# A change to a kernel

A Trainium2 kernel in raw Bass. Each change is traced through the code before it is run; then its result is given, and at the end why.

## The inputs

From the reference program:

~~~python
kernel_name = 'mk_cond_seq_d2_seqx_r4_d72e26'
~~~

The reference program's inputs, by name, type and shape:

~~~text
x: float32 [32, 256, 256]
cond_2048: float32 [32, 512]
mask_BxS_ff1: float32 [32, 256]
mask_BxS_ik0: int32 [32, 256]
L0_cond_norm_w: float32 [256]
L0_cond_norm_b: float32 [256]
L0_cond_q_w: float32 [256, 256]
L0_cond_q_b: float32 [256]
L0_cond_k_w: float32 [256, 256]
L0_cond_k_b: float32 [256]
L0_cond_v_w: float32 [256, 256]
L0_cond_v_b: float32 [256]
L0_cond_emb_w: float32 [512, 512]
L0_cond_emb_b: float32 [512]
L0_cond_sb_norm_w: float32 [256]
L0_cond_sb_norm_b: float32 [256]
L0_cond_out_w: float32 [256, 256]
L0_cond_out_b: float32 [256]
L1_cond_norm_scale: float32 [256]
L1_cond_norm_bias: float32 [256]
L1_cond_Wq: float32 [256, 256]
L1_cond_bq: float32 [256]
L1_cond_Wk: float32 [256, 256]
L1_cond_bk: float32 [256]
L1_cond_Wv: float32 [256, 256]
L1_cond_bv: float32 [256]
L1_cond_film_emb_W: float32 [512, 512]
L1_cond_film_emb_b: float32 [512]
L1_cond_film_norm_scale: float32 [256]
L1_cond_film_norm_bias: float32 [256]
L1_cond_film_out_W: float32 [256, 256]
L1_cond_film_out_b: float32 [256]
~~~

## The kernel

This version passes the check below. Parts that the changes do not touch are left out, as marked.

~~~python
from contextlib import ExitStack
import numpy as np
import concourse.bass as bass
from concourse import mybir
F32 = mybir.dt.float32
F32R = mybir.dt.float32r
I32 = mybir.dt.int32
ALU = mybir.AluOpType
ACT = mybir.ActivationFunctionType
AX = mybir.AxisListType
B = 32
T = 256
D = 256
# ... lines 14 to 24 left out
    "R1.6 S3.7 S2.0 S2.1 R1.7 S2.2 S2.3 S2.4 S2.5 S2.6 S2.7 S1.0 S1.1 S1.2 S1.3 S1.4 S1.5 S1.6 S1.7"
).split()
LOADS = (4, 2, 1, 5)
SHIFTS, MASKS = slice(3, 128, 32), slice(7, 128, 32)
TURNS = B + 5
# ... lines 30 to 35 stand in the diff
    return 16 * copies * (n // ring + 1)
def stage(t, i, lag):
    s = 8 * t + i - lag
    return s // 8, s % 8
def places():
    place, had, count, b = {}, {}, {"R": 0, "S": 0}, 0
    order = [(kind, *stage(t, int(i), LAG_M if kind == "R" else LAG_S)) for t in range(B) for kind, i in UNITS]
# ... lines 43 to 45 left out
    for kind, n, j in order:
        if not ok(n):
            continue
        count[kind] += 1
        if count["S"] == 0:
            b = 1 if count["R"] % 2 else 2
        elif kind == "S" and count["R"] == 8 * B:
            b = 0 if b == 1 else 1
        else:
            b = (b + 1) % 3
        place[kind, n, j] = b, had.get(b)
        had[b] = kind, n, j
    return place, had
# ... lines 59 to 64 stand in the diff
            return scope.enter_context(nc.sbuf_tensor("sb_" + name, shape, dt))
        def sem(name):
            return ctx.enter_context(nc.semaphore(name))
        psT = [ctx.enter_context(nc.psum_tensor(f"psT{i}", [128, 1024], F32)) for i in range(2)]
        psMM = ctx.enter_context(nc.psum_tensor("psM", [128, 1024], F32))
# ... lines 70 to 73 left out
        psX = ctx.enter_context(nc.psum_tensor("psX", [128, 512], F32))
        Woh = [sb(f"Woh{l}", [128, 2, D]) for l in range(2)]
        Wol = [sb(f"Wol{l}", [128, 2, D]) for l in range(2)]
        W0h, W0l = sb("W0h", [128, 3, 2, D]), sb("W0l", [128, 3, 2, D])
        W1h, W1l = sb("W1h", [128, 3, 2, D]), sb("W1l", [128, 3, 2, D])
        with ExitStack() as first:
            heads_of = [[sb(f"{c}s{i}", [128, 8, T], scope=first) for c in "QK"] for i in range(RING)]
            Qs, Ks = ([pair[w] for pair in heads_of] for w in range(2))
        later = [sb(f"v{i}", [128, 2, T]) for i in range(8 * RING)]
        Vp = [sb(f"Vp{i}", [128, 2, H, 17]) for i in range(RING)]
        ident = sb("ident", [128, 128])
        xt = [sb(f"xt{i}", [128, 2, D]) for i in range(2)]
        xn = sb("xn", [128, 2, D])
        xT = sb("xT", [128, 2, T])
        xT2 = sb("xT2", [128, 2, T])
        qp = [sb(f"qp{i}", [128, 2, 2, T]) for i in range(2)]
        yT = [sb(f"yT{i}", [128, 4, T]) for i in range(2)]
        yr = sb("yr", [128, 2, D])
        Yn = [sb(f"Yn{i}", [128, 4, 2, 2, 32]) for i in range(2)]
        rb = sb("rb", [128, 5, D])
        ob0, qb1, vb1, ob1 = (rb[:, r:r + 1, :].to_broadcast([128, 2, D]) for r in range(1, 5))
        vb = sb("vb", [128, 2, D])
# ... lines 96 to 102 left out
        rs = sb("rs", [128, 4])
        nm = sb("nm", [128, 4])
        rd = sb("rd", [128, H])
        rd2 = sb("rd2", [128, 4, 8])
        xT1 = [xT[:, :, :], xT2[:, :, :]]
# ... lines 108 to 122 left out
        xTl = [sb(f"xTl{i}", [128, 2, T]) for i in range(2)]
        with ExitStack() as first:
            EW = sb("EW", [128, 2, 4, 2 * D], scope=first)
        with ExitStack() as first:
            P = [sb(f"P{i}", [128, 1024], scope=first) for i in range(4)]
        last = [sb(f"w{i}", [128, 2, T]) for i in range(8)]
        with ExitStack() as first:
            W0 = sb("W0", [128, 3, 2, D], scope=first)
            W1 = sb("W1", [128, 3, 2, D], scope=first)
            Wo = [sb(f"Wo{l}", [128, 2, D], scope=first) for l in range(2)]
            cond_sb = sb("cond", [B, 2 * D], scope=first)
            tc = sb("tc", [128, 4, B], scope=first)
            fr, ones = (sb(n, [32, 2, T], scope=first) for n in ("fr", "ones"))
            sc = sb("sc", [128, 2, 2, B], scope=first)
            ev = sb("ev", [128, 2, 4, B], scope=first)
            es = sb("es", [128, 2, 2 * D], scope=first)
            sum4 = sb("sum4", [128, B], scope=first)
            mrow, mr2, mr3, keep = (sb(f"m{i}", [B, T], scope=first) for i in range(4))
            irow = sb("irow", [B, T], I32, scope=first)
# ... lines 142 to 147 stand in the diff
            return units.pop(0)
        y0 = [unit() for _ in range(3)]
        xr = [unit() for _ in range(3)]
        xb = [unit() for _ in range(2)]
        ub, th = ([[unit() for _ in range(2)], None] for _ in range(2))
# ... lines 153 to 161 left out
        R = [psT[0][:, 0:512], psT[0][:, 512:1024], psT[1][:, 0:512], psT[1][:, 512:1024],
             psM[0][:, :], psM[1][:, :], psY[:, :], psX[:, :]]
        r_qt, r_kt, r_o1, r_f1, r_k, r_tr = (R[b].rearrange("p (k t) -> p k t", k=2) for b in (2, 3, 4, 5, 6, 7))
        r_o0, r_kv = r_f1, r_k
        r_last = (R[7][:, 0:D], R[3][:, 0:D])
        r_qv = psT[0][:, :].rearrange("p (i w t) -> p i w t", i=2, w=2)
        Wqvh, Wqvl = (w[:, 0:3:2, :, :].rearrange("p w k n -> p k w n") for w in (W1h, W1l))
        apart = {("q", 0): R[0], ("k", 0): R[1], ("v", 0): R[2], ("q", 1): R[0], ("v", 1): R[1]}
        def home(what, n):
            return apart.get((what, n), psX[:, :])
        s_ld = [sem(f"s_ld{i}") for i in range(4)]
# ... lines 173 to 178 stand in the diff
        s_vm, s_vb, s_v = sem("s_vm"), sem("s_vb"), sem("s_v")
        s_sm, s_mx, s_cx, s_ct, s_cs = (sem(f"s_{n}") for n in ("sm", "mx", "cx", "ct", "cs"))
        s_cin = [sem(f"s_cin{i}") for i in range(2)]
        s_sT, s_ex, s_pv, s_ye, s_yt, s_yd, s_yr, s_y = (
            sem(f"s_{n}") for n in ("sT", "ex", "pv", "ye", "yt", "yd", "yr", "y"))
        s_yo = [sem(f"s_yo{i}") for i in range(2)]
        p_ve, p_pe, p_act, p_pool, p_mneg, p_film = (
            sem(f"p_{n}") for n in ("ve", "pe", "act", "pool", "mneg", "film"))
        p_fill, p_vb, s_cond = sem("p_fill"), sem("p_vb"), sem("s_cond")
        p_sum, p_zero = sem("p_sum"), sem("p_zero")
        s_md = sem("s_md")
        e_y0 = [sem(f"e_y0{i}") for i in range(3)]
        e_xr = [sem(f"e_xr{i}") for i in range(3)]
        e_kr = [sem(f"e_kr{i}") for i in range(2)]
        e_out = [sem(f"e_out{i}") for i in range(7)]
        (e_f0, e_f1, e_o0, e_o1, e_tr, e_k, e_qv, e_kt, e_qt, e_kv, e_y) = (
            sem(f"e_{n}") for n in ("f0", "f1", "o0", "o1", "tr", "k", "qv", "kt", "qt", "kv", "y"))
        (e_u0, e_u1, e_t0, e_t1, e_xn, e_xT, e_ke, e_kn, e_vk, e_qe, e_yn) = (
            sem(f"e_{n}") for n in ("u0", "u1", "t0", "t1", "xn", "xT", "ke", "kn", "vk", "qe", "yn"))
        (e_h0, e_h1, e_x1, e_st0, e_st1, e_xl, e_dq, e_mk, e_mq, e_bd, e_ken, e_yd, e_ob) = (
            sem(f"e_{n}") for n in ("h0", "h1", "x1", "st0", "st1", "xl", "dq", "mk", "mq", "bd", "ken", "yd",
                                    "ob"))
        e_hlast = sem("e_hlast")
        e_xb, e_xo, e_rs0, e_rs1, e_qs = (sem(f"e_{n}") for n in ("xb", "xo", "rs0", "rs1", "qs"))
        e_hh0, e_hh1, e_hl0, e_hl1, e_kd, e_kb, s_wo = (
            sem(n) for n in ("e_hh0", "e_hh1", "e_hl0", "e_hl1", "e_kd", "e_kb", "s_wo"))
# ... lines 205 to 212 left out
        def _(sp):
            def xload(n):
                sp.dma_start(xt[n % 2][:, :, :], x[n].rearrange("(k p) d -> p k d", p=128)).then_inc(s_x[n % 2], 16)
            def filled(i):
                for w, tile in enumerate((Qs[i], Ks[i])):
                    sp.dma_start(tile[3:128:4, :, :], ones[:, w:w + 1, :].to_broadcast([32, 8, T])).then_inc(p_fill, 16)
            xload(0)
# ... lines 220 to 226 left out
            xload(1)
            sp.dma_start(W0[:, 2, :, :], weights[:, 0, 2]).then_inc(s_lw[2], 16)
            sp.dma_start(rb[:, 0, :], rows[0:1, :].to_broadcast([128, D])).then_inc(s_ld[1], 16)
# ... lines 230 to 238 left out
            def others():
                sp.dma_start(W1[:, :, :, :], weights[:, 1, 0:3]).then_inc(s_ld[3], 16)
                sp.dma_start(diag[:, :], diag_d).then_inc(s_ld[3], 16)
                sp.dma_start(rb[:, 1:5, :], rows[1:5].rearrange("(a r) n -> a r n", a=1).to_broadcast([128, 4, D]))\
# ... lines 243 to 247 left out
            def parts(n, w):
# ... lines 249 to 251 left out
                if w:
                    for o in range(2):
                        sp.dma_start(dst[64 * o + 7:64 * o + 64:32, :, :],
                                     md[n].rearrange("c (a t) -> c a t", a=1).to_broadcast([2, 8, T])).then_inc(b, 16)
                else:
                    sp.dma_start(dst[SHIFTS, :, :], zero[:, :]).then_inc(b, 16)
                sp.wait_ge(s_hi, 2 * n + w + 1)
                for r in ((0, 2), (0, 1))[w]:
# ... lines 260 to 265 stand in the diff
            def ystore(n):
                sp.wait_ge(s_y, n + 1)
                sp.dma_start(yd[n], Yn[n % 2][:, :, :, :, :].rearrange("p a i k c -> p (a i k c)")).then_inc(s_yo[n % 2], 16)
            def load(n):
                if n >= 3:
                    sp.wait_ge(e_xb, n - 2)
                sp.dma_start(xr[n % 3], x[n].rearrange("(k p) d -> p k d", p=128)).then_inc(e_xr[n % 3], 16)
            def yload(n):
# ... lines 274 to 276 left out
                by_block = yd[n].rearrange("(b s) (a e) -> a s b e", s=32, a=4)
                tile = y0[n % 3].rearrange("p k t -> p (k t)").rearrange("p (b e) -> p b e", b=4)
                for q in range(4):
                    sp.dma_start(tile[32 * q:32 * q + 32, :, :], by_block[q]).then_inc(e_y0[n % 3], 16)
            def key_mask(n):
                if n >= 2:
                    sp.wait_ge(e_mk, n - 1)
                sp.dma_start(kr[n % 2][:, 0, :], nd[n:n + 1, :].to_broadcast([128, T])).then_inc(e_kr[n % 2], 16)
            def second(t):
# ... lines 286 to 292 left out
                        sp.wait_ge(e_ob, B + i)
                        sp.dma_start(out[B - 1, 128 * i:128 * i + 128, :], x1[(B - 1) % 7][:, i, :])\
                            .then_inc(e_out[(B - 1) % 7], 16)
                elif ok(t - 6):
                    n = t - 6
# ... lines 298 to 308 stand in the diff
                    parts(t, 0)
                if ok(t - 2):
# ... lines 311 to 316 stand in the diff
                    others()
                if t == 2:
                    sp.wait_ge(s_md, 32)
                if t == B:
                    for n in range(3):
# ... lines 322 to 335 left out
        def _(g):
# ... lines 337 to 339 left out
            def xnorm(n):
                g.wait_ge(s_st, 4 * n + 4)
                if n >= 1:
                    g.wait_ge(s_xn, n)
                k = slice(0, 2)
                g.tensor_scalar(ve[:, k], mv[:, k, 1], EPS, None, ALU.add).then_inc(s_rs, 1)
                g.wait_ge(s_rs, 3 * n + 1)
                g.tensor_tensor(rs[:, k], ve[:, k], ph[:, :], ALU.pow).then_inc(s_rs, 1)
                g.tensor_scalar(nm[:, k], mv[:, k, 0], -1.0, 0.0, ALU.mult, ALU.add).then_inc(s_rs, 1)
# ... lines 349 to 360 stand in the diff
                    g.wait_ge(s_y, n)
                k = slice(2, 4)
                g.tensor_scalar(ve[:, k], mv[:, k, 1], EPS, None, ALU.add).then_inc(s_yr, 1)
                g.wait_ge(s_yr, 3 * n + 1)
                g.tensor_tensor(rs[:, k], ve[:, k], ph[:, :], ALU.pow).then_inc(s_yr, 1)
                g.tensor_scalar(nm[:, k], mv[:, k, 0], -1.0, 0.0, ALU.mult, ALU.add).then_inc(s_yr, 1)
# ... lines 367 to 369 left out
                for k in range(2):
                    ins = g.tensor_scalar(Yn[n % 2][:, :, :, k, :].rearrange("p a i c -> p i a c"),
                                          yr[:, k, :].rearrange("p (i a c) -> p i a c", i=2, a=4),
                                          nm[:, 2 + k:3 + k], rs[:, 2 + k:3 + k], ALU.add, ALU.mult)
                ins.then_inc(s_y, 1)
            def split(n, w):
                g.wait_ge(s_qf, 2 * n + w + 1)
                g.tensor_scalar(qp[w][:, 0, :, :].bitcast(F32R), qp[w][:, 1, :, :], 1.0, 0.0, ALU.mult, ALU.add)\
                    .then_inc(s_hi, 1)
                g.wait_ge(s_hi, 2 * n + w + 1)
                g.tensor_tensor(qp[w][:, 1, :, :].bitcast(F32R), qp[w][:, 1, :, :], qp[w][:, 0, :, :], ALU.subtract)\
                    .then_inc(s_lo, 1)
            def csplit(n):
# ... lines 383 to 387 left out
                g.tensor_scalar(hi.bitcast(F32R), c, 1.0, 0.0, ALU.mult, ALU.add).then_inc(s_cx, 1)
                g.wait_ge(s_cx, 2 * n + 1)
                g.tensor_tensor(lo.bitcast(F32R), c, hi, ALU.subtract).then_inc(s_cx, 1)
            def vmask(n):
                if n == 0:
                    g.wait_ge(p_act, 1)
                g.wait_ge(s_vb, n + 1)
                if n >= RING:
                    g.wait_ge(s_pv, 4 * (n - RING) + 4)
                for k in range(2):
                    ins = g.tensor_scalar(Vp[n % RING][:, k, :, 0:16], vb[:, k, :].rearrange("p (h d) -> p h d", d=DH),
                                          mT[:, k, n:n + 1], 1.0, ALU.mult, ALU.mult)
                ins.then_inc(s_v, 1)
            g.wait_ge(p_pool, 2)
            xnorm(0)
# ... lines 403 to 406 left out
            def xb_(n):
# ... lines 408 to 412 left out
                g.tensor_tensor(xb[n % 2], xr[n % 3], ob0, ALU.add).then_inc(e_xb, 1)
            def rs_(n, l, used):
# ... lines 415 to 418 left out
                g.tensor_scalar(ve[:, k], mv[:, k, 1], EPS, None, ALU.add).then_inc(e_rs[l], 1)
                g.wait_ge(e_rs[l], 4 * n + 1)
                g.tensor_tensor(rs[:, k], ve[:, k], ph[:, :], ALU.pow).then_inc(e_rs[l], 1)
                g.wait_ge(e_rs[l], 4 * n + 2)
                g.tensor_tensor(ve[:, k], mv[:, k, 0], rs[:, k], ALU.mult).then_inc(e_rs[l], 1)
                g.wait_ge(e_rs[l], 4 * n + 3)
                g.tensor_scalar(nm[:, k], ve[:, k], -1.0, None, ALU.mult).then_inc(e_rs[l], 1)
            def last_rs(i):
# ... lines 427 to 429 left out
                g.tensor_scalar(ve[:, k], mv[:, k, 1], EPS, None, ALU.add).then_inc(e_rs1, 1)
                g.wait_ge(e_rs1, 4 * n + 2 * i + 1)
                g.tensor_tensor(rs[:, k], ve[:, k], ph[:, i:i + 1], ALU.pow).then_inc(e_rs1, 1)
            def xo_(n):
                g.wait_ge(e_xn, n + 1)
                g.tensor_tensor(x1[n % 7], x1[n % 7], ob1, ALU.add).then_inc(e_xo, 1)
            def kb_(n):
# ... lines 437 to 439 left out
                g.tensor_tensor(kb[:, 0, :], kx[:, :], bq[:, 4:6], ALU.add).then_inc(e_kb, 1)
                g.wait_ge(e_kb, 2 * n + 1)
                g.tensor_tensor(kb[:, 1, :], bq[:, 4:6], kb[:, 0, :], ALU.subtract).then_inc(e_kb, 1)
            def ken_(n):
# ... lines 444 to 446 left out
                for i in range(2):
                    ins = g.tensor_scalar(ken[:, i, :], ke[:, i, :], kd2[:, i:i + 1], 1.0, ALU.mult, ALU.mult)
                ins.then_inc(e_ken, 1)
            def hl_(n):
# ... lines 451 to 453 left out
                g.tensor_tensor(hl[1][n % 2].bitcast(F32R), hb[1][n % 2], hh[1][n % 2], ALU.subtract).then_inc(e_hl1, 1)
            def qs_(n):
                g.wait_ge(e_mq, n + 1)
                q4 = tq[n % 2].rearrange("p k (h d) -> p (k h) d", d=DH)
                g.tensor_tensor(q4, q4, qm[:, :].rearrange("p (h a) -> p h a", a=1).to_broadcast([128, 2 * H, DH]),
                                ALU.add).then_inc(e_qs, 1)
            def second(t):
# ... lines 461 to 468 left out
                    xo_(t - 1)
                if ok(t - 2):
                    ken_(t - 2)
                if ok(t - 5):
                    hl_(t - 5)
# ... lines 474 to 490 stand in the diff
            csplit(B - 1)
            g.wait_ge(s_sT, 8 * (B - 3))
            xb_(0)
            ynorm(B - 4)
            rs_(0, 0, e_xn)
# ... lines 496 to 533 left out
        def _(a):
            a.wait_ge(s_ld[0], 16 * LOADS[0])
            a.activation(ones[:, :, :].bitcast(F32R), fr[:, :, :], ACT.Identity)
            a.wait_ge(p_pe, 1)
            for k, dst in enumerate((mT, kT)):
                ins = a.activation(dst[:, :, :], psX[:, 2 * B * k:2 * B * k + 2 * B].rearrange("p (k b) -> p k b", k=2),
                                   ACT.Identity)
# ... lines 541 to 545 left out
                if G >= 4:
                    a.wait_ge(s_pv, (G - 4) // 2 + 1)
                a.activation(P[G % 4][:, :], pairs[place["S", n, g][0]][:, :], ACT.Exp).then_inc(s_ex, 1)
            def exps(t, i):
                n, g = stage(t, i, LAG_S)
# ... lines 551 to 561 stand in the diff
                    a.wait_ge(s_in[w][(n - 1) % RING], landed(n - 1, RING, (4, 5)[w]))
                for o in range(2):
                    ins = a.activation(qp[w][:, 1, o, :], home("qk"[w], n)[:, T * o:T * o + T], ACT.Identity,
                                       bias=bq[:, 2 * w + o:2 * w + o + 1])
                ins.then_inc(s_qf, 1)
            def cturned(n):
# ... lines 568 to 570 left out
                a.activation(ct[:, :].bitcast(F32R), psY[0:64, 0:128], ACT.Identity).then_inc(s_cs, 1)
            def yturn(n, half):
                a.wait_ge(s_pv, 4 * n + 2 * half + 2)
                if n >= 2:
                    a.wait_ge(s_yt, 2 * n - 2)
                a.activation(yT[n % 2][:, 2 * half:2 * half + 2, :], psY[:, :].rearrange("p (g t) -> p g t", g=2),
                             ACT.Identity).then_inc(s_ye, 1)
            def u_(n, l, src):
# ... lines 579 to 583 left out
                for d in range(2):
                    ins = a.activation(ub[l][n % 2][:, d, :], src[:, d, :], ACT.Identity,
# ... lines 586 to 589 left out
                if n >= 2:
                    a.wait_ge(e_h[l], n - 1)
                a.activation(th[l][n % 2], ub[l][n % 2], ACT.Tanh).then_inc(e_t[l], 1)
            def xn_(n):
                a.wait_ge(e_rs0, 4 * n + 4)
# ... lines 595 to 601 stand in the diff
                ins.then_inc(e_xn, 1)
            def yn_(n):
                a.wait_ge(e_rs1, 4 * n + 4)
                if n >= 2:
                    a.wait_ge(e_f1, n - 1)
                for i in range(2):
                    ins = a.activation(yn[n % 2][:, i, :], yr[:, i, :], ACT.Identity, bias=nm[:, 2 + i:3 + i],
                                       scale=rs[:, 2 + i:3 + i])
                ins.then_inc(e_yn, 1)
            def xT_(n):
# ... lines 612 to 615 left out
                a.activation(xT1[n % 2].bitcast(F32R), r_tr, ACT.Identity).then_inc(e_xT, 1)
# ... lines 617 to 624 left out
            def vk_(n):
# ... lines 626 to 628 left out
                for i in range(2):
                    ins = a.activation(vk[n % 2][:, i, :], r_qv[:, i, 1, :], ACT.Identity, scale=kT[:, i, n:n + 1])
                ins.then_inc(e_vk, 1)
            def hh_(n, l):
# ... lines 633 to 635 left out
                a.activation(hh[l][n % 2].bitcast(F32R), hb[l][n % 2], ACT.Identity).then_inc(e_hh[l], 1)
# ... lines 637 to 641 left out
            def kn_(n):
# ... lines 643 to 645 left out
                a.activation(kn[n % 2], r_kt, ACT.Identity).then_inc(e_kn, 1)
# ... lines 647 to 672 left out
            def last_u(d):
                a.wait_ge(e_f1, B)
                a.wait_ge(e_h1, B - 2)
                a.activation(ub[1][last][:, d, :], r_f1[:, d, :], ACT.Identity, bias=FB[:, 1, d, B - 1:B],
# ... lines 677 to 681 left out
            def last_hh(d):
                a.wait_ge(e_h1, B + d)
                a.wait_ge(e_o1, B - 2)
                a.activation(hh[1][last][:, d, :].bitcast(F32R), hb[1][last][:, d, :], ACT.Identity)\
                    .then_inc(e_hh1, 1)
            def biases(w):
                a.wait_ge(p_pe, 2 + w)
                a.wait_ge(s_ld[1], 16 * LOADS[1])
                for c in range(2 * w, 2 * w + 2):
                    ins = a.activation(bq[:, c:c + 1], psM[w][:, c % 2:c % 2 + 1], ACT.Identity, bias=col[:, 0, 4 + c:5 + c])
                ins.then_inc(p_act, 1)
                a.wait_ge(p_act, 2 + w)
            def embedded(l):
                a.wait_ge(p_pe, 6 + l)
                a.activation(es[:, l, :], psT[0][:, 512 * l:512 * l + 512], ACT.Identity).then_inc(p_act, 1)
            def gathered():
                a.wait_ge(p_pe, 9)
                a.activation(ev[:, :, :, :], psT[0][:, 0:8 * B].rearrange("p (l o b) -> p l o b", l=2, o=4), ACT.Identity)
                for o in range(2):
                    a.activation(bq[:, 4 + o:5 + o], psT[0][:, 256 + o:257 + o], ACT.Identity,
                                 bias=col[:, 1, 6 + o:7 + o])
                    ins = a.activation(bq[:, 6 + o:7 + o], psT[0][:, 258 + o:259 + o], ACT.Identity,
                                       bias=col[:, 1, 16 + o:17 + o])
                ins.then_inc(p_act, 1)
            for t in range(B):
# ... lines 707 to 715 left out
                if ok(t - 4):
                    yturn(t - 4, 0)
# ... lines 718 to 727 left out
                if ok(t - 4):
                    yturn(t - 4, 1)
# ... lines 730 to 743 left out
            yturn(B - 4, 0)
            exponents(B - 4, 7)
            exponents(B - 3, 0)
            yturn(B - 4, 1)
# ... lines 748 to 752 left out
            yturn(B - 3, 0)
# ... lines 754 to 758 left out
            yturn(B - 3, 1)
# ... lines 760 to 765 left out
            yturn(B - 2, 0)
# ... lines 767 to 776 left out
            yturn(B - 2, 1)
# ... lines 778 to 782 left out
            yturn(B - 1, 0)
# ... lines 784 to 789 left out
            yturn(B - 1, 1)
# ... lines 791 to 840 left out
        def _(v):
            def stats(n, k):
                if k == 0:
                    v.wait_ge(s_x[n % 2], landed(n, 2))
                    if n >= 1:
                        v.wait_ge(s_xn, n)
                v.bn_stats(st[:, k, :], xt[n % 2][:, k, :]).then_inc(s_st, 1)
                v.wait_ge(s_st, 4 * n + 2 * k + 1)
                v.bn_aggr(mv[:, k, :], st[:, k, :]).then_inc(s_st, 1)
            v.memset(psY[:, T:2 * T], 0.0).then_inc(p_zero, 1)
            stats(0, 0)
            stats(0, 1)
# ... lines 853 to 855 left out
            v.tensor_scalar(keep[:, :], mr3[:, :], -1.0, 1.0, ALU.mult, ALU.add).then_inc(p_mneg, 1)
            v.wait_ge(p_mneg, 2)
            v.tensor_scalar(mr3[:, :], mr3[:, :], NEG, None, ALU.mult).then_inc(p_mneg, 1)
            v.tensor_scalar(mr2[:, :], mrow[:, :], -1.0, 1.0, ALU.mult, ALU.add).then_inc(p_ve, 1)
            v.wait_ge(p_ve, 1)
            v.tensor_scalar(mr2[:, :], mr2[:, :], -1000000.0, None, ALU.mult).then_inc(p_ve, 1)
# ... lines 862 to 864 left out
            v.tensor_tensor(mp[:, 1, :].bitcast(F32R), mr2[:, :], mp[:, 0, :], ALU.subtract).then_inc(p_ve, 1)
            def first_weight(n):
                v.wait_ge(s_lw[n], 16)
                for k in range(2):
                    ins = v.tensor_scalar(W0h[:, n, k, :].bitcast(F32R), W[0][n][:, k, :], col[:, 0, k:k + 1], None,
                                          ALU.mult)
                ins.then_inc(s_w0, 1)
                v.wait_ge(s_w0, 2 * n + 1)
                for k in range(2):
                    ins = v.scalar_tensor_tensor(W0l[:, n, k, :].bitcast(F32R), W[0][n][:, k, :], col[:, 0, k:k + 1],
                                                 W0h[:, n, k, :], ALU.mult, ALU.subtract)
# ... lines 876 to 878 left out
            def film(m):
                if m < 2:
                    v.wait_ge(p_act, 7)
                    for d in range(2):
                        v.tensor_scalar(sc[:, m, d, :], ev[:, m, d, :], col[:, m, 8 + d:9 + d], 1.0, ALU.add, ALU.add)\
                            .then_inc(p_film, 1)
                elif m < 6:
                    l, d = divmod(m - 2, 2)
                    v.wait_ge(p_film, 6)
                    v.tensor_scalar(FA[:, l, d, :], sc[:, l, d, :], col[:, l, 12 + d:13 + d], 0.5, ALU.mult, ALU.mult)\
                        .then_inc(p_film, 1)
                    v.scalar_tensor_tensor(FB[:, l, d, :], sc[:, l, d, :], col[:, l, 14 + d:15 + d], ev[:, l, 2 + d, :],
                                           ALU.mult, ALU.add).then_inc(p_film, 1)
                elif m < 8:
                    v.wait_ge(p_film, 14)
                    for d in range(2):
                        v.tensor_scalar(FB[:, m - 6, d, :], FB[:, m - 6, d, :], col[:, m - 6, 10 + d:11 + d], 0.5, ALU.add,
                                        ALU.mult).then_inc(p_film, 1)
# ... lines 897 to 901 left out
            def second_weight(n, part, k):
                if part == 0:
                    v.tensor_scalar(W1h[:, n, k, :].bitcast(F32R), W[1][n][:, k, :], col[:, 1, k:k + 1], None, ALU.mult)\
                        .then_inc(s_w1, 1)
                else:
                    v.wait_ge(s_w1, 4 * n + 2)
                    v.scalar_tensor_tensor(W1l[:, n, k, :].bitcast(F32R), W[1][n][:, k, :], col[:, 1, k:k + 1],
                                           W1h[:, n, k, :], ALU.mult, ALU.subtract).then_inc(s_w1, 1)
            def out_weight(l, m):
                if m == 0:
                    v.tensor_copy(Woh[l][:, :, :].bitcast(F32R), Wo[l][:, :, :]).then_inc(s_wo, 1)
                else:
                    v.wait_ge(s_wo, 3 * l + 1)
                    v.tensor_tensor(Wol[l][:, m - 1, :].bitcast(F32R), Wo[l][:, m - 1, :], Woh[l][:, m - 1, :],
                                    ALU.subtract).then_inc(s_wo, 1)
            def for_later(m):
                if m < 10:
                    film(m)
                elif m < 22:
                    second_weight((m - 10) // 4, (m - 10) // 2 % 2, m % 2)
                elif m < 28:
# ... lines 923 to 927 left out
                scores = pairs[place["R", n, j][0]][:, :].rearrange("p (k t) -> p k t", k=4)
                v.tensor_reduce(cm[n % 2][:, 4 * j:4 * j + 4], scores, AX.X, ALU.max, negate=True).then_inc(s_mx, 1)
            def xlow(n):
                v.wait_ge(s_xT, n + 1)
                if n >= 1:
# ... lines 933 to 938 stand in the diff
                    v.wait_ge(p_vb, 1)
                else:
                    v.wait_ge(s_v, n)
                v.tensor_tensor(vb[:, :, :], home("v", n).rearrange("p (k d) -> p k d", k=2),
                                rb[:, 0:1, :].to_broadcast([128, 2, D]), ALU.add).then_inc(s_vb, 1)
            def divide(n, k):
                v.wait_ge(s_yt, 2 * n + k + 1)
                if n >= 1:
                    v.wait_ge(s_y, n)
                ps = psY[:, :].rearrange("p (h d) -> p h d", d=32)
                v.reciprocal(rd[:, :], ps[:, :, 16]).then_inc(s_yd, 1)
                v.wait_ge(s_yd, 8 * n + 4 * k + 1)
                v.tensor_tensor(yr[:, k, :].rearrange("p (h d) -> p h d", d=DH), ps[:, :, 0:16],
                                rd[:, :].rearrange("p (h a) -> p h a", a=1).to_broadcast([128, H, DH]),
                                ALU.mult).then_inc(s_yd, 1)
# ... lines 954 to 965 left out
            def h_(n, l):
# ... lines 967 to 969 left out
                v.scalar_tensor_tensor(hb[l][n % 2], th[l][n % 2], 1.0, ub[l][n % 2], ALU.add, ALU.mult)\
                    .then_inc(e_h[l], 1)
            def x1_(n):
# ... lines 973 to 976 left out
                v.tensor_tensor(x1[n % 7], r_o0, xb[n % 2], ALU.add).then_inc(e_x1, 1)
# ... lines 978 to 995 left out
            def xl_(n):
# ... lines 997 to 1000 left out
                v.tensor_tensor(xTl[n % 2][:, :, :].bitcast(F32R), r_tr, xT1[n % 2], ALU.subtract).then_inc(e_xl, 1)
            def dk_(n):
# ... lines 1003 to 1006 left out
                for i in range(2):
                    ins = v.tensor_tensor_reduce(km[:, i, :], r_k[:, i, :], kr[n % 2][:, 0, :], 1.0, 2.0 * NEG, ALU.add,
# ... lines 1009 to 1015 left out
            def bd_(n):
# ... lines 1017 to 1019 left out
                for f in range(2):
                    ins = v.scalar_tensor_tensor(BD[:, 2 * (n % 2) + f, 0:128], r_kv[:, f, 0:128], bq[:, 6 + f:7 + f],
                                                 diag[:, :], ALU.add, ALU.mult)
                ins.then_inc(e_bd, 1)
            def yd_(n):
# ... lines 1025 to 1032 left out
                v.tensor_tensor(yr[:, :, :].rearrange("p i (f h e) -> p (i f) h e", f=2, e=DH),
                                ps[:, :, 0:128].rearrange("p c (h e) -> p c h e", e=DH),
                                rd2[:, :, :].rearrange("p c (h a) -> p c h a", a=1).to_broadcast([128, 4, 8, DH]),
                                ALU.mult).then_inc(e_yd, 1)
            def hl_(n):
# ... lines 1038 to 1040 left out
                v.tensor_tensor(hl[0][n % 2].bitcast(F32R), hb[0][n % 2], hh[0][n % 2], ALU.subtract).then_inc(e_hl0, 1)
            def ob_(n):
                v.wait_ge(e_o1, n + 1)
                v.wait_ge(e_xo, n + 1)
                v.tensor_tensor(x1[n % 7], r_o1, x1[n % 7], ALU.add).then_inc(e_ob, 1)
            last = (B - 1) % 2
            def last_yd(i):
# ... lines 1048 to 1053 left out
                v.tensor_tensor(yr[:, i, :].rearrange("p (f h e) -> p f h e", f=2, e=DH),
                                ps[:, c, 0:128].rearrange("p c (h e) -> p c h e", e=DH),
                                rd2[:, c, :].rearrange("p c (h a) -> p c h a", a=1).to_broadcast([128, 2, 8, DH]),
                                ALU.mult).then_inc(e_yd, 1)
# ... lines 1058 to 1064 left out
            def last_yn():
# ... lines 1066 to 1068 left out
                for i in range(2):
                    ins = v.tensor_scalar(yn[n % 2][:, i, :], yr[:, i, :], mv[:, 2 + i, 0:1], rs[:, 2 + i:3 + i],
                                          ALU.subtract, ALU.mult)
                ins.then_inc(e_yn, 1)
            def last_h(d):
                v.wait_ge(e_t1, B + d)
                v.wait_ge(e_o1, B - 2)
                v.scalar_tensor_tensor(hb[1][last][:, d, :], th[1][last][:, d, :], 1.0, ub[1][last][:, d, :], ALU.add,
                                       ALU.mult).then_inc(e_h1, 1)
            def last_hl(d):
                v.wait_ge(e_hh1, B + d)
                v.wait_ge(e_o1, B - 2)
                v.scalar_tensor_tensor(hl[1][last][:, d, :].bitcast(F32R), hb[1][last][:, d, :], 1.0,
                                       hh[1][last][:, d, :], ALU.mult, ALU.subtract).then_inc(e_hlast, 1)
            def last_ob(i):
# ... lines 1084 to 1086 left out
                v.tensor_tensor(x1[n % 7][:, i, :], r_last[i], x1[n % 7][:, i, :], ALU.add).then_inc(e_ob, 1)
            def dq_(n):
# ... lines 1089 to 1091 left out
                v.tensor_tensor(tq[n % 2], r_qv[:, :, 0, :], qb1, ALU.add).then_inc(e_dq, 1)
# ... lines 1093 to 1132 left out
            def first_turn():
                first_weight(1)
                stats(1, 0)
                stats(1, 1)
                v.wait_ge(s_rs, 6)
                v.wait_ge(s_xtr, 1)
                for k in range(2):
                    ins = v.tensor_scalar(xn[:, k, :], xt[1][:, k, :], mv[:, k, 0:1], rs[:, k:k + 1],
                                          ALU.subtract, ALU.mult)
                ins.then_inc(s_xn, 1)
                first_weight(2)
                v.wait_ge(p_pe, 4)
                v.tensor_tensor(rb[:, 0, :], rb[:, 0, :], psY[:, 0:256], ALU.add).then_inc(p_vb, 1)
            def swish():
                v.tensor_reduce(sum4[:, :], ident[:, :].rearrange("p (j b) -> p b j", j=4), AX.X, ALU.add)\
                    .then_inc(p_sum, 1)
                v.wait_ge(p_act, 4)
                v.scalar_tensor_tensor(cT[:, :, :], tc[:, :, :], 1.0, psY[:, 0:4 * B].rearrange("p (k b) -> p k b", k=4),
                                       ALU.add, ALU.mult).then_inc(p_film, 1)
                v.wait_ge(p_film, 1)
                v.tensor_scalar(cT[:, :, :], cT[:, :, :], 0.5, None, ALU.mult).then_inc(p_film, 1)
            for t in range(B):
                if t == 3:
                    v.wait_ge(p_pe, 8)
                    v.tensor_tensor(rb[:, 2, :], rb[:, 2, :], psT[0][:, 512:768], ALU.add).then_inc(p_ve, 1)
                maxima(t, 0)
# ... lines 1159 to 1171 stand in the diff
                    swish()
                maxima(t, 3)
# ... lines 1174 to 1181 stand in the diff
                    divide(t - 4, 0)
# ... lines 1183 to 1192 stand in the diff
            ystats(B - 5, 1)
            reduce(B - 2, 6)
            reduce(B - 2, 7)
            reduce(B - 1, 0)
            reduce(B - 1, 1)
            divide(B - 4, 0)
# ... lines 1199 to 1203 left out
            divide(B - 4, 1)
# ... lines 1205 to 1209 left out
            divide(B - 3, 0)
# ... lines 1211 to 1220 left out
            divide(B - 3, 1)
# ... lines 1222 to 1225 left out
            divide(B - 2, 0)
            ystats(B - 2, 0)
            divide(B - 2, 1)
# ... lines 1229 to 1231 left out
            divide(B - 1, 0)
            ystats(B - 1, 0)
            divide(B - 1, 1)
# ... lines 1235 to 1295 left out
        def _(pe):
# ... lines 1297 to 1307 left out
            def turned(dst, src):
                for a in range(2):
                    for b in range(2):
                        ins = pe.transpose(dst[:, a, 128 * b:128 * b + 128], src[b][:, 128 * a:128 * a + 128],
# ... lines 1312 to 1337 left out
            for n, src in enumerate((mrow, keep)):
                for k in range(2):
                    c = 2 * B * n + B * k
                    ins = pe.transpose(psX[:, c:c + B], src[:, 128 * k:128 * k + 128], ident[0:B, 0:B])
            ins.then_inc(p_pe, 1)
            pe.wait_ge(p_act, 1)
            def freed_pair(kind, n, j):
                b, before = place[kind, n, j]
# ... lines 1346 to 1372 left out
            def for_maxima(n, j):
# ... lines 1374 to 1376 left out
                if 8 * n + j == 0:
                    pe.wait_ge(s_vb, 1)
# ... lines 1379 to 1385 left out
            def values(n, gr, free=False):
# ... lines 1387 to 1391 left out
                elif gr == 0 and n >= 1:
                    pe.wait_ge(s_yd, 8 * n - 2)
                elif gr == 0:
                    pe.wait_ge(s_cs, 2)
                elif gr == 2:
                    pe.wait_ge(s_ye, 2 * n + 1)
                for m in range(2):
                    for j in range(4):
                        Pj = P[(8 * n + 2 * gr + j // 2) % 4]
                        c0, y0 = 512 * (j % 2) + 256 * m, T * (gr % 2)
                        ins = pe.matmul(psY[32 * j:32 * j + 17, y0:y0 + T], Vp[n % RING][:, m, 4 * gr + j, :],
                                        Pj[:, c0:c0 + 256], start=(m == 0), stop=(m == 1))
                ins.then_inc(s_pv, 1)
            def cturn(n, free=False):
# ... lines 1406 to 1408 left out
                elif n >= 2:
                    pe.wait_ge(s_ye, 2 * n - 2)
                elif n >= 1:
# ... lines 1412 to 1414 left out
            def yturn(n, k, free=False):
                if free or not ok(n + 2):
                    pe.wait_ge(s_ye, 2 * n + 2)
                if free:
                    pass
                elif k == 1:
                    pe.wait_ge(s_yd, 8 * n + 2)
                elif ok(n + 2):
                    pe.wait_ge(s_cs, n + 3)
                for q in range(4):
                    ins = pe.transpose(psY[:, 128 * q:128 * q + 128], yT[n % 2][:, q, 128 * k:128 * k + 128],
                                       ident[:, :])
                ins.then_inc(s_yt, 1)
            def xturn(n):
                pe.wait_ge(s_xn, n + 1)
                if n == 2:
                    pe.wait_ge(s_qf, 4)
                elif n >= 3:
                    pe.wait_ge(s_vb, n)
                for d in range(2):
                    for k in range(2):
                        ins = pe.transpose(psX[:, 256 * d + 128 * k:256 * d + 128 * k + 128],
                                           xn[:, k, 128 * d:128 * d + 128], ident[:, :])
                ins.then_inc(s_xtr, 1)
# ... lines 1439 to 1444 stand in the diff
                    pe.wait_ge(s_w0, 2 * w + 2)
                for o in range(2):
                    ins = product(home("qk"[w], n)[:, 256 * o:256 * o + 256], (W0h[:, w, :, :], W0l[:, w, :, :]), (xT, xT2), o=o)
                ins.then_inc(s_qm, 1)
            def vals(n):
                if n >= 1:
                    pe.wait_ge(s_qf, 2 * n + 2)
                else:
                    pe.wait_ge(s_w0, 6)
                for k in range(2):
                    dst = home("v", n)[:, 256 * k:256 * k + 256]
                    ins = product(dst, (xT, xT2), (W0h[:, 2, :, :], W0l[:, 2, :, :]), o=k)
                ins.then_inc(s_vm, 1)
            def o0_(n):
                if n == 0:
                    kind, m, i = at_last[2]
                    pe.wait_ge(s_mx if kind == "R" else s_ex, 8 * m + i + 1)
# ... lines 1462 to 1465 left out
                elif n >= 1:
                    pe.wait_ge(e_x1, n)
                natural(r_o0, 0, n).then_inc(e_o0, 1)
            def k_(n):
# ... lines 1470 to 1475 left out
                elif n >= 1:
# ... lines 1477 to 1480 left out
            def qv_(n):
# ... lines 1482 to 1484 left out
                elif n >= 1:
# ... lines 1486 to 1547 left out
            def tr_(n):
                if n == 0:
                    pe.wait_ge(s_vb, B)
# ... lines 1551 to 1553 left out
                turned(r_tr, [xn[:, i, :] for i in range(2)]).then_inc(e_tr, 1)
# ... lines 1555 to 1601 left out
            def embeddings(step):
# ... lines 1603 to 1608 left out
                elif step == 1:
                    pe.wait_ge(s_vb, 2)
                    embed(1).then_inc(p_pe, 1)
                elif step == 2:
# ... lines 1613 to 1617 left out
                elif step == 3:
                    pe.wait_ge(p_act, 6)
                    gather(1)
                    column(psT[0][:, 258:260], 1, 2).then_inc(p_pe, 1)
                else:
                    pe.wait_ge(p_act, 6)
                    row(psT[0][:, 512:768], 1, 0).then_inc(p_pe, 1)
            for t in range(B):
# ... lines 1626 to 1632 stand in the diff
                if t == 3:
                    embeddings(3)
                if ok(t - 4):
                    values(t - 4, 0)
                    values(t - 4, 1)
# ... lines 1638 to 1656 left out
                if t in RAMP:
# ... lines 1658 to 1663 left out
                if ok(t) and t not in RAMP:
                    qk(t, 1)
                if t == 0:
                    second_column()
                if ok(t - 4):
                    yturn(t - 4, 0)
# ... lines 1670 to 1678 stand in the diff
                if t == 2:
                    embeddings(4)
            for_maxima(B - 2, 3)
            scored(B - 4, 4)
            for_maxima(B - 2, 4)
# ... lines 1684 to 1703 left out
            yturn(B - 4, 0, True)
# ... lines 1705 to 1716 left out
            yturn(B - 4, 1, True)
# ... lines 1718 to 1737 left out
            yturn(B - 3, 0, True)
# ... lines 1739 to 1748 left out
            yturn(B - 3, 1, True)
# ... lines 1750 to 1756 left out
            yturn(B - 2, 0, True)
# ... lines 1758 to 1760 left out
            yturn(B - 2, 1, True)
# ... lines 1762 to 1767 left out
            yturn(B - 1, 0, True)
            pe.wait_ge(s_yd, 8 * (B - 1) + 2)
            yturn(B - 1, 1, True)
# ... lines 1771 to 1816 left out
def packed(inputs):
    w = [by_d(layer(inputs, 0, "q_w k_w")) + layer(inputs, 0, "v_w out_w"), layer(inputs, 1, "Wq Wk Wv film_out_W")]
    w = np.stack([np.stack([np.asarray(a).reshape(2, 128, D) for a in ws]) for ws in w])
# ... lines 1820 to 1824 left out
    fill = np.zeros((2, 16, 2, T), np.float32)
    fill[:, 1::8, 0] = fill[:, 0::8, 1] = 1.0
    r = np.stack([np.asarray(a) for a in layer(inputs, 0, "v_b out_b") + layer(inputs, 1, "bq bv film_out_b")])
    return {
        "weights": np.ascontiguousarray(w.transpose(3, 0, 1, 2, 4)),
        "emb": np.ascontiguousarray(e.reshape(2, 4, 128, 2 * D).transpose(2, 0, 1, 3)),
# ... lines 1831 to 1834 left out
        "fill": fill.reshape(32, 2, T),
    }
def kernel(**inputs):
# ... lines 1838 to 1845 left out
    for name, a in (given | packed(inputs)).items():
        a = np.ascontiguousarray(a)
        arrays[f"in_{name}"] = a
        args.append(nc.dram_tensor(f"in_{name}", a.shape, mybir.dt.from_np(a.dtype), kind="ExternalInput").ap())
    args.append(nc.dram_tensor("out_0", (B, T, D), F32, kind="ExternalOutput").ap())
# ... lines 1851 to 1853 left out
~~~

## The check

Each version is built for the chip and then run in the instruction-level simulator with its race detector on. The run must end, and the outputs must be finite and agree with the reference within bounds. A version can fail by a data race, a semaphore race, a deadlock, NaN or inf, wrong values, a read of memory that it has not written, or a refusal by the build. The simulator fills memory that was never written with NaN and refuses most reads of bytes that still belong to an earlier tile.

## Change 1, to the kernel above

~~~diff
--- before.py
+++ after.py
@@ -30,6 +30,7 @@
 ROUNDS = B + 6
 EARLY = 2
 RAMP = (2, 3)
+BY_BLOCK = 6
 def ok(n):
     return 0 <= n < B
 def landed(n, ring, copies=1):
@@ -59,6 +60,7 @@
 def kernel_body(nc, x, cond, mask_f, mask_i, weights, emb, cols, rows, ident_d, diag_d, fill, out):
     md = nc.dram_tensor("mask_parts", (B, 2, T), F32, kind="Internal").ap()
     nd = nc.dram_tensor("key_mask", (B, T), F32, kind="Internal").ap()
+    xnd = nc.dram_tensor("x_normed", (B, 128, 2 * D), F32, kind="Internal").ap()
     yd = nc.dram_tensor("y_normed", (B, 128, 2 * D), F32, kind="Internal").ap()
     with ExitStack() as ctx:
         def sb(name, shape, dt=F32, scope=ctx):
@@ -142,6 +144,8 @@
             mp = sb("mp", [B, 2, T], scope=first)
         own = [sb(f"u{i}", [128, 2, T]) for i in range(13)]
         yF = [sb(f"yF{i}", [128, 2, T]) for i in range(2)]
+        xs = sb("xs", [128, 4, 2, 2, 32])
+        xB, xF = (sb(n, [128, 2, T]) for n in ("xB", "xF"))
         W = [[w[:, n, :, :] for n in range(3)] + [Wo[l][:, :, :]] for l, w in enumerate((W0, W1))]
         units = [u[:, :, :] for u in own + later + last]
         def unit():
@@ -173,6 +177,7 @@
         s_x = [sem(f"s_x{i}") for i in range(2)]
         s_st, s_rs, s_xn, s_xtr, s_xT, s_xl = (sem(f"s_{n}") for n in ("st", "rs", "xn", "xtr", "xT", "xl"))
         s_w0, s_w1 = sem("s_w0"), sem("s_w1")
+        s_nd, s_nb, s_xf = sem("s_nd"), sem("s_nb"), sem("s_xf")
         s_lw = [sem(f"s_lw{i}") for i in range(3)]
         s_qm, s_qf, s_hi, s_lo = (sem(f"s_{n}") for n in ("qm", "qf", "hi", "lo"))
         s_in = [[sem(f"s_{c}in{i}") for i in range(RING)] for c in "qk"]
@@ -260,6 +265,17 @@
                     sp.dma_start(dst[r:128:4, :, :], qp[w][:, 0, :, :]).then_inc(b, 16)
                 sp.wait_ge(s_lo, 2 * n + w + 1)
                 sp.dma_start(dst[1 + w:128:4, :, :], qp[w][:, 1, :, :]).then_inc(b, 16)
+            def nstore(n):
+                sp.wait_ge(s_xn, n + 1)
+                sp.dma_start(xnd[n], xs[:, :, :, :, :].rearrange("p a i k c -> p (a i k c)")).then_inc(s_nd, 16)
+            def nblocks(n):
+                sp.wait_ge(s_nd, 16 * (n - BY_BLOCK + 1))
+                if n > BY_BLOCK:
+                    sp.wait_ge(s_xf, n - BY_BLOCK)
+                by_block = xnd[n].rearrange("(b s) (a e) -> a s b e", s=32, a=4)
+                tile = xB[:, :, :].rearrange("p k t -> p (k t)").rearrange("p (b e) -> p b e", b=4)
+                for q in range(4):
+                    sp.dma_start(tile[32 * q:32 * q + 32, :, :], by_block[q]).then_inc(s_nb, 16)
             def c_in(n):
                 sp.wait_ge(s_cs, n + 1)
                 sp.dma_start(Qs[n % RING][SHIFTS, :, :], ct[:, :]).then_inc(s_cin[n % 2], 16)
@@ -298,11 +314,16 @@
                     sp.wait_ge(e_ob, n + 1)
                     sp.dma_start(out[n].rearrange("(k p) d -> p k d", p=128), x1[n % 7]).then_inc(e_out[n % 7], 16)
             for t in range(TURNS):
-                if ok(t + 2):
+                if ok(t + 2) and t < BY_BLOCK - 1:
                     sp.wait_ge(s_xn, t + 1)
                     xload(t + 2)
+                if ok(t + 3) and t >= BY_BLOCK - 1:
+                    sp.wait_ge(s_xn, t + 2)
+                    xload(t + 3)
                 if ok(t - 5):
                     ystore(t - 5)
+                if ok(t + 2) and t + 2 > BY_BLOCK:
+                    nstore(t + 2)
                 if t < RING:
                     sp.wait_ge(p_fill, 32 * t + 32)
                 if ok(t):
@@ -311,6 +332,12 @@
                     c_in(t - 2)
                 if ok(t):
                     parts(t, 1)
+                if t + 2 == BY_BLOCK:
+                    sp.wait_ge(s_xn, t + 2)
+                    xload(t + 3)
+                    nstore(t + 2)
+                if ok(t + 2) and t + 2 >= BY_BLOCK:
+                    nblocks(t + 2)
                 if t + 1 < RING:
                     filled(t + 1)
                 if t == 0:
@@ -349,12 +376,23 @@
                 if n == 1:
                     return
                 g.wait_ge(s_rs, 3 * n + 3)
-                if n >= 1:
+                if n > BY_BLOCK:
+                    g.wait_ge(s_nd, 16 * (n - BY_BLOCK))
+                elif 1 <= n < BY_BLOCK:
                     g.wait_ge(s_xtr, n)
                 for k in range(2):
-                    ins = g.tensor_scalar(xn[:, k, :], xt[n % 2][:, k, :], nm[:, k:k + 1], rs[:, k:k + 1],
-                                          ALU.add, ALU.mult)
+                    if n < BY_BLOCK:
+                        ins = g.tensor_scalar(xn[:, k, :], xt[n % 2][:, k, :], nm[:, k:k + 1], rs[:, k:k + 1],
+                                              ALU.add, ALU.mult)
+                    else:
+                        ins = g.tensor_scalar(xs[:, :, :, k, :].rearrange("p a i c -> p i a c"),
+                                              xt[n % 2][:, k, :].rearrange("p (i a c) -> p i a c", i=2, a=4),
+                                              nm[:, k:k + 1], rs[:, k:k + 1], ALU.add, ALU.mult)
                 ins.then_inc(s_xn, 1)
+            def xlow(n):
+                g.wait_ge(s_xT, n + 1)
+                g.wait_ge(s_vm, n)
+                g.tensor_tensor(xT2[:, :, :].bitcast(F32R), xF[:, :, :], xT[:, :, :], ALU.subtract).then_inc(s_xl, 1)
             def ynorm(n):
                 g.wait_ge(s_yd, 8 * n + 8)
                 if n >= 1:
@@ -474,17 +512,23 @@
                 if ok(t - 3):
                     rs_(t - 3, 1, e_yn)
             for t in range(B):
+                if t >= BY_BLOCK:
+                    xlow(t)
                 if ok(t - 5):
                     ynorm(t - 5)
                 if ok(t - 2):
                     csplit(t - 2)
                 if ok(t - 1):
                     vmask(t - 1)
-                if ok(t + 1):
+                if t + 1 < BY_BLOCK:
                     xnorm(t + 1)
+                elif ok(t + 2):
+                    xnorm(t + 2)
                 if ok(t):
                     split(t, 0)
                     split(t, 1)
+                if t + 2 == BY_BLOCK:
+                    xnorm(t + 2)
             ynorm(B - 5)
             csplit(B - 2)
             vmask(B - 1)
@@ -551,11 +595,15 @@
                 if ok(n):
                     exponents(n, g)
             def xturned(n):
-                a.wait_ge(s_xtr, n + 1)
+                if n < BY_BLOCK:
+                    a.wait_ge(s_xtr, n + 1)
+                    src = psX[:, :].rearrange("p (k t) -> p k t", k=2)
+                else:
+                    a.wait_ge(s_xf, n - BY_BLOCK + 1)
+                    src = xF[:, :, :]
                 if n >= 1:
                     a.wait_ge(s_vm, n)
-                a.activation(xT[:, :, :].bitcast(F32R), psX[:, :].rearrange("p (k t) -> p k t", k=2),
-                             ACT.Identity).then_inc(s_xT, 1)
+                a.activation(xT[:, :, :].bitcast(F32R), src, ACT.Identity).then_inc(s_xT, 1)
             def qk(n, w):
                 a.wait_ge(s_qm, 2 * n + w + 1)
                 if n >= 1:
@@ -595,7 +643,7 @@
                 if n >= 1:
                     a.wait_ge(e_tr, n)
                 else:
-                    a.wait_ge(s_xtr, B)
+                    a.wait_ge(s_xtr, BY_BLOCK)
                 for i in range(2):
                     ins = a.activation(xn[:, i, :], x1[n % 7][:, i, :], ACT.Identity, bias=nm[:, i:i + 1],
                                        scale=rs[:, i:i + 1])
@@ -933,6 +981,13 @@
                     v.wait_ge(s_vm, n)
                 v.tensor_tensor(xT2[:, :, :].bitcast(F32R), psX[:, :].rearrange("p (k t) -> p k t", k=2),
                                 xT[:, :, :], ALU.subtract).then_inc(s_xl, 1)
+            def xturn(n):
+                v.wait_ge(s_nb, 64 * (n - BY_BLOCK + 1))
+                if n > BY_BLOCK:
+                    v.wait_ge(s_xl, n)
+                v.transpose(xF[:, :, :].rearrange("p i t -> p (i t)").rearrange("p (q b s) -> p b q s", q=4, b=4),
+                            xB[:, :, :].rearrange("p k t -> p (k t)").rearrange("p (b q c) -> p b q c", b=4, q=4))\
+                    .then_inc(s_xf, 1)
             def vbias(n):
                 v.wait_ge(s_vm, n + 1)
                 if n == 0:
@@ -1159,13 +1214,15 @@
                 if t in RAMP:
                     xlow(t)
                 maxima(t, 1)
-                if ok(t) and t not in RAMP:
+                if t < BY_BLOCK and t not in RAMP:
                     xlow(t)
                 if t == 0:
                     first_turn()
                 maxima(t, 2)
-                if t >= 1 and ok(t + 1):
+                if 1 <= t < BY_BLOCK - 1:
                     stats(t + 1, 0)
+                elif t >= BY_BLOCK - 1 and ok(t + 2):
+                    stats(t + 2, 0)
                 if ok(t - 5):
                     ystats(t - 5, 1)
                 if t == 1:
@@ -1174,8 +1231,10 @@
                 if t >= 4:
                     for_later(t - 4)
                 maxima(t, 4)
-                if t >= 1 and ok(t + 1):
+                if 1 <= t < BY_BLOCK - 1:
                     stats(t + 1, 1)
+                elif t >= BY_BLOCK - 1 and ok(t + 2):
+                    stats(t + 2, 1)
                 maxima(t, 5)
                 maxima(t, 6)
                 if ok(t - 4):
@@ -1183,10 +1242,17 @@
                 maxima(t, 7)
                 if ok(t - 4):
                     ystats(t - 4, 0)
+                if t >= BY_BLOCK:
+                    divide(t - 4, 1)
+                if t + 1 >= BY_BLOCK and ok(t + 1):
+                    xturn(t + 1)
                 if ok(t):
                     vbias(t)
-                if ok(t - 4):
+                if ok(t - 4) and t < BY_BLOCK:
                     divide(t - 4, 1)
+                if t + 2 == BY_BLOCK:
+                    stats(t + 2, 0)
+                    stats(t + 2, 1)
             reduce(B - 2, 3)
             reduce(B - 2, 4)
             reduce(B - 2, 5)
@@ -1439,6 +1505,8 @@
             def qk(n, w):
                 if w == 0:
                     pe.wait_ge(s_xl, n + 1)
+                    if n >= BY_BLOCK:
+                        pe.wait_ge(s_vb, n)
                 elif n >= 2:
                     pe.wait_ge(s_qf, 2 * n + 1)
                 if n == 0:
@@ -1626,7 +1694,7 @@
                 rowmax(t, 0)
                 rowmax(t, 1)
                 scores(t, 0)
-                if ok(t):
+                if t < BY_BLOCK:
                     xturn(t)
                 if t == 2:
                     embeddings(1)
@@ -1670,9 +1738,10 @@
                 rowmax(t, 7)
                 scores(t, 6)
                 scores(t, 7)
-                if ok(t):
-                    vals(t)
-                if ok(t - 4):
+                if t >= BY_BLOCK:
+                    yturn(t - 4, 1)
+                vals(t)
+                if 4 <= t < BY_BLOCK:
                     yturn(t - 4, 1)
                 if t == 1:
                     embeddings(0)
~~~

### Trace

1. Hunks, in order.
- BY_BLOCK = 6. New DRAM `xnd`; new SBUF `xs`, `xB`, `xF`, 2 KiB per partition each, allocated after `yF`. New semaphores `s_nd`, `s_nb`, `s_xf`.
- SP: `nstore` and `nblocks` are added; xloads run one item further ahead from t=4.
- Pool: `xnorm` writes `xs` from n=6, one item further ahead; a Pool `xlow` is added.
- ACT: `xturned` reads `xF` from n=6; the `s_xtr` wait before the first `xn_` falls from B to 6.
- DVE: `xturn` is added, `xlow` stops after 5, `stats` runs further ahead, and `divide(t-4,1)` moves ahead of `vbias`.
- PE: `qk` gains a wait on `s_vb`, `xturn` stops after 5, and `yturn(t-4,1)` moves before `vals`.

2. Are xloads, stats and xnorms each issued once per item? SP: 0, 1, then t=0..4 gives 2..6, the late block at t=4 gives 7, and t=5..28 gives 8..31. DVE: 0, 1, then 2..5 at t=1..4, 6 at the end of t=4, and 7..31 at t=5..29. Pool: t+1<6 covers up to 5, t=4 ends with 6, and t=5..29 gives 7..31. Each item appears once and in order, so the constants 4n+…, 3n+… and `s_xn` n+1 still count.

3. `xt` slot reuse: xload(7) overwrites slot 1 after `s_xn >= 6`, which is xnorm(5). xload(8) at t=5 waits for `s_xn >= 7`, which is xnorm(6). In general xload(t+3) waits for xnorm(t+1). `mv` reuse is held by `v.wait_ge(s_xn, n)` in `stats`. No overwrite is possible.

4. `xs` is single. xnorm(7) waits `s_nd >= 16`, xnorm(8) waits 32. nstore(7) needs `s_xn >= 8`, hence xnorm(7), hence nstore(6) landed. Two nstores therefore never share `s_nd` in flight. The Trainium skill warns that two DMAs in flight on one semaphore can fill each other's count; that cannot happen here.

5. `xnd` to `xB`: nblocks(6) waits 16 and nblocks(7) waits 32, the full increments, so the DRAM bytes have landed. `xB` reuse: nblocks(n) waits `s_xf >= n-6`, meaning xturn(n-1) has finished reading. Four DMAs give 64 per item, and the next four are issued only after xturn consumed the last 64, so `64*(n-5)` is sound.

6. Values. `xs[p,a,i,k,c]` holds token 128k+p, feature 128i+32a+c. Row offset in `xnd` is a·128+i·64+k·32+c. `by_block[a]` puts (s,b,e) into partition 32a+s, column 128b+e. The transpose takes block (b,q) with q=2i+k and writes it at 128q+32b. The Trainium skill gives the Vector transpose as independent 32×32 blocks, so partition 32a+c, column 256i+128k+32b+s receives token 128k+32b+s, feature 128i+32a+c. That is exactly `xT[p,i,token]`. The views have three free dims with unit inner step; both operands are in SBUF.

7. Readers of `xF`: ACT xturned(n) waits `s_xf >= n-5`; Pool xlow(n) follows through `s_xT`. Overwrite by xturn(n+1) waits `s_xl >= n+1`, after both reads. `xT` and `xT2` rewrites wait `s_vm >= n`, PE's last use. At the changeover, Pool's xlow(6) needs `s_vm` 6, which follows DVE's xlow(5), so the two incrementers of `s_xl` are ordered.

8. Does psX lose its guard with xturn gone? The old `xturn` wait on `s_vb` was what protected home("v", n-1). `qk(n,0)` now has `pe.wait_ge(s_vb, n)`. At n=6 it needs vbias(5), after which `qk(6,0)` may write psX. The k write waits `s_qf` 2n+1 and `vals` waits 2n+2. The bank has one user at a time.

9. Could the waits close a cycle? The tail fixes the lags: loop ends before for_maxima(B-2,3), so LAG_M is 13, and exponents(B-4,7) gives LAG_S 25. maxima(t,4) is thus item t-2, needing no SP work of turn t. nstore(t+2) before parts(t,0) waits xnorm(t+2), after stats(t+2,1), after maxima(t,4); Pool already places that xnorm ahead of split(t), on which parts(t,0) waits. nblocks(t+2) waits xturn(t+1), at the end of DVE turn t; that needs nblocks(t+1) from SP turn t-1 and xlow(t) from the top of Pool turn t. DVE turn t uses xload(t+2), issued in SP turn t-1.

10. Pool's `xlow(t)` now stands before ynorm(t-5), csplit(t-2) and vmask(t-1). It needs xturn(t), in DVE turn t-1, which needs ynorm(t-6) from Pool turn t-1 and PE's yturn(t-5,1), now before vals(t-1). ACT's xturned(t) call lies in lines left out; what precedes it there cannot be seen. Exponents in turn t concern items t-4 and t-3, whose csplit was in earlier Pool turns. On printed lines there is no cycle.

11. First turn of the new path: SP at t=4 after parts(4,1) waits `s_xn` 6, then 7. That needs stats(6) at DVE's end of t=4, behind divide(0,1) and vbias(4), which need PE yturn(0,1) and vals(4); neither waits on later SP work. For t=4 PE still has vals before yturn, and DVE still vbias before divide. From 6 both orders flip together. At t=5 DVE runs xturn(6) first, on nblocks(6) from SP t=4. It moves on.

12. Reused bytes. The closed scope holds W0 6, W1 6, Wo 4, cond 2, tc 0.5, fr/ones 4, sc 0.5, ev 1, es 4, sum4 0.125, four m-rows 4, irow 1, mp 2: 35.125 KiB. own+yF is 30, so `xs` covers parts of mr2, mr3 and keep; `xB` keep, irow, mp; `xF` mp. SP waits `s_md` 32 at t=2, before xload(6), stats(6) and the first `xs` write; the mask transposes precede `p_pe` 1. These early reads are ordered before it.

13. Space grows from 35.125 to 36 KiB, 896 bytes. Several allocations are left out, so the total cannot be formed.

14. Second phase: `xn` is last read by PE xturn(5), so `s_xtr >= 6` is now the reachable final count; B would have hung. tr_(0) waits `s_vb` B. Loop ends: nblocks and xnorm stop at 31 for t=29, xturn at t=30, Pool xlow at t=31. divide(27,1) precedes the tail's ystats(B-5,1).

15. Weighing: no fault is established. The riskiest new access is the psX write by `qk(n,0)`, closed by `pe.wait_ge(s_vb, n)`; next is single `xB`, closed by `s_xf`. What remains is the 896-byte growth and an unseen ACT position. A pass is forecast.

Verdict before the run: it passes the check (chance of passing: 80 in 100).

### Result

The version passed the check. It also gave the right result on a Trainium2 chip.

## Why change 1 passed

A near version deadlocked:

~~~text
DeadlockException: Deadlock detected!
simulate(): machine quiescent with 41 timeline(s) still parked — deadlock:
  Core 0: DVE waits for an instruction of its own.
  Core 0: DVE is stuck at I-6961 (TensorTensor, kernel.py:1006): s_yd (Sem147) is 19 and must be >= 21. DVE I-6961 (TensorTen
~~~

From that version to this one:

~~~diff
--- before.py
+++ after.py
@@ -1241,10 +1241,10 @@
                     divide(t - 4, 0)
                 maxima(t, 7)
+                if ok(t - 4):
+                    ystats(t - 4, 0)
                 if t >= BY_BLOCK:
                     divide(t - 4, 1)
                 if t + 1 >= BY_BLOCK and ok(t + 1):
                     xturn(t + 1)
-                if ok(t - 4):
-                    ystats(t - 4, 0)
                 if ok(t):
                     vbias(t)
~~~

The place that could most easily break is the early `divide(t - 4, 1)`. Within an item, `s_yd` is counted in a fixed order. `divide(n, 0)` adds two. After its own reciprocal, `divide(n, 1)` waits for `8 * n + 4 * k + 1`, which counts on two increments from `ystats(n, 0)` in between.

The near version put `ystats(t - 4, 0)` after the moved divide. Its first such trip is t = 6, item 2: 16 from the earlier items, 2 from `divide(2, 0)` and 1 from the reciprocal make 19, and the wait needs 16 + 4 + 1 = 21. These are the message's two numbers, on a DVE TensorTensor. The missing two would come from `ystats(2, 0)`, behind it on the same engine, hence "DVE waits for an instruction of its own". The body of `ystats` is left out; the two increments are inferred from 21 - 19.

In this version `ystats(t - 4, 0)` stands before `if t >= BY_BLOCK:` and its `divide(t - 4, 1)`, so the count reaches 21. The rule comes from the code, and the message confirms it. The other new accesses are closed by waits, among them those on `s_nd`, `s_nb`, `s_xf`, `s_xl` and `s_vb`.

The trace in hindsight. The forecast was right, but no step counted `s_yd` inside the moved divide, the place where the near version hung. Step 9's search ("Could the waits close a cycle?") and step 10's "On printed lines there is no cycle" looked across engines and left out the DVE's own order of `ystats(t - 4, 0)` and `divide(t - 4, 1)`.

Step 9's "LAG_S 25" is false: `exponents(B-4,7)` follows left-out tail lines, while the first score unit of the PE tail is `scored(B - 4, 4)`, giving 256 - 228 = 28. Exponents of turn t still concern items t-4 and t-3.

Steps 4, 5, 7 and 8 recount correctly and carry the hand-over of `xs`, `xB`, `xF` and psX. Steps 10 and 13 rested on left-out lines; the pass settles the ACT position and that the space sufficed.

To carry over. When a change moves a block that waits on a semaphore its own engine increments, recount that semaphore at the first moved trip, including the increments of neighbouring blocks now before or behind it.
